# A change to a kernel

A Trainium2 kernel in raw Bass. Each change is traced through the code before it is run; then its result is given, and at the end why.

## The inputs

From the reference program:

~~~python
kernel_name = 'mk_flamingo_gated_d1_seqx_r4_e39b7e'
~~~

The reference program's inputs, by name, type and shape:

~~~text
x: float32 [8, 512, 256]
ctx_1024: float32 [8, 1601, 256]
g_xattn: float32 [1]
g_ffn: float32 [1]
L0_xattn_Wq: float32 [256, 256]
L0_xattn_Wk: float32 [256, 256]
L0_xattn_Wv: float32 [256, 256]
L0_xattn_Wo: float32 [256, 256]
L0_ffn_router_w: float32 [8, 256]
L0_ffn_w1: float32 [8, 256, 1024]
L0_ffn_w2: float32 [8, 1024, 256]
~~~

## The kernel

This version passes the check below. Parts that the changes do not touch are left out, as marked.

~~~python
from contextlib import ExitStack
import numpy as np
import concourse.bass as bass
from concourse import mybir
ALU = mybir.AluOpType
ACT = mybir.ActivationFunctionType
AX = mybir.AxisListType
F32 = mybir.dt.float32
BF16 = mybir.dt.bfloat16
I32 = mybir.dt.int32
U32 = mybir.dt.uint32
SP_ENGINE = mybir.EngineType.SP
DVE_ENGINE = mybir.EngineType.DVE
P = 128
B, N, D = 8, 512, 256
L = 1601
H = 16
DH = D // H
E, HID = 8, 1024
EPS = 1e-5
PLAN_STEPS = 18
KC = D // P
NT = N // P
LT = (L + P - 1) // P
GH = 4
G = H // GH
STEPS = G * LT
UNITS = 2 * STEPS
RING = 4
SLOTS = 3
# ... lines 31 to 34 left out
KCOLS = [(L * i) // KCHUNK for i in range(KCHUNK + 1)]
# ... lines 36 to 38 left out
TOKENS = B * N
ROW = D + 2
BLK = 128
REGION = TOKENS + BLK
SPARE = E * REGION
NBLK = (2 * TOKENS) // BLK + E - 1
HC = HID // P
# ... lines 46 to 69 left out
class Iteration:
    def __init__(self, b, tail=True, cur=True, nxt=True):
        self.b, self.tail, self.cur, self.next = b, tail, cur, nxt
        has = {"tail": tail, "cur": cur, "next": nxt}
        self.first = isinstance(b, int) and b < 0
        self.ahead = nxt and not (isinstance(b, int) and b + 2 >= B)
        self.table = FIRST_FILL_AT if self.first else FILL_AT
        order = [self.table[s] for s in sorted(self.table) if has[self.table[s][0]]]
        self.number = {(name, i): n for n, (_, name, i) in enumerate(order)}
        self.fills = len(order)
        full = len(FILL_AT)
        before = sum(1 for kind, _, _ in FILL_AT.values() if kind == "next")
        first = before + sum(1 for kind, _, _ in FILL_AT.values() if kind != "tail")
        if isinstance(b, int) and b < 1:
            self.base = (0, before)[b + 1]
        elif isinstance(b, int) and b == B:
            self.base = first + full * (B - 2) + full - before
        else:
            self.base = (b - 1) * full + first
    def fill(self, s):
        if s not in self.table:
            return None
        kind, name, i = self.table[s]
        return (name, i) if {"tail": self.tail, "cur": self.cur, "next": self.next}[kind] else None
    def halves(self, s):
        now, after = self.fill(s), self.fill(s + 1)
        if self.first:
            return [(now, (0, 1))] if now else []
        begun = after and after[0] in HALVED and after != ("v", VF - 1)
        assert not (begun and now) or now[0] in HALVED
        if now:
            split = now[0] in HALVED and now != ("v", VF - 1)
            return [(now, (1,) if split else (0, 1))]
        return [(after, (0,))] if begun else []
    def two_banks(self, name, i):
        return self.first and name in ("k", "v") and i % KCHUNK > 0
    def chunk(self, name, i):
        c = i if name == "q" else KC + i
        n = N if name == "q" else KCOLS[i % KCHUNK + 1] - KCOLS[i % KCHUNK]
        return c, (FIRST_ORDER if self.first else ORDER).index(c), n
    def made(self, name, i):
        return self.base + self.number[(name, i)] + 1
def over_batches(eng, run):
    run(Iteration(-1, tail=False, cur=False))
    run(Iteration(0, tail=False))
# ... lines 115 to 121 stand in the diff
def wait_apart(eng, sem, value, passed):
    eng.wait_ge(sem, value)
    eng.sem_inc(passed, 1)
class Chain:
    def __init__(self, eng, sem, before):
        self.eng, self.sem, self.n, self.any = eng, sem, before, False
    def __call__(self, ins):
        self.n, self.any = self.n + 1, True
        ins.then_inc(self.sem, 1)
    def settle(self):
        if self.any:
            self.eng.wait_ge(self.sem, self.n)
def in_turn(chain, steps):
    chain.settle()
# ... lines 136 to 138 left out
def attention_and_routing(nc, ctx, block, keep, x, ctx_t, g_xattn, g_ffn, wq_t, wk_t, wv_t, wo_t, router_t,
                          w1, w2, out, routed, q_parts_dram, k_parts_dram):
    ident, tri, ones, pad_row, plan = (keep[name] for name in ("ident", "tri", "ones", "pad_row", "plan"))
    w1_all, w2_all, pads_in, expert_in = (keep[name] for name in ("w1_all", "w2_all", "pads_in", "expert_in"))
    x_rows = x.rearrange("b (t p) c -> b p t c", p=P)
    out_rows = out[0:TOKENS, :].rearrange("(b t p) c -> b p t c", p=P, t=NT)
    ctx_rows = ctx_t.rearrange("b (k p) l -> b p k l", p=P)
    def sb(name, shape, dt=F32):
        return ctx.enter_context(nc.sbuf_tensor(name, shape, dt))
    def sem(name):
        return ctx.enter_context(nc.semaphore(name))
# ... lines 150 to 162 left out
    x_in, attn = (room[:, i, :].rearrange("p (t c) -> p t c", t=NT) for i in (0, 2))
    x_t, attn_t = (room[:, i, :].rearrange("p (k n) -> p k n", k=KC) for i in (1, 3))
    x2 = sb("x2", [P, NT, D])
    routed_rows = sb("routed_rows", [P, 2, NT, ROW])
    parts = sb("parts", [P, 2, 3, N], BF16)
    resid = sb("resid", [P, 2, N])
    o_acc = sb("o_acc", [P, N])
    row_t = sb("row_t", [P, KC, N])
    projections = sb("projections", [P, 4, KC, D])
    wq_sb, wk_sb, wv_sb, wo_sb = (projections[:, i, :, :] for i in range(4))
    router_sb = sb("router_sb", [P, KC, E])
    gx = sb("gx", [P, 1])
    gf = sb("gf", [P, 1])
    tgx = sb("tgx", [P, 1])
    tgf = sb("tgf", [P, 1])
# ... lines 178 to 180 left out
    rden = sb("rden", [P, NT, GH])
# ... lines 182 to 184 left out
    stats2 = sb("stats2", [P, NT, 6])
    mv2 = sb("mv2", [P, NT, 2])
    rstd2 = sb("rstd2", [P, 2, NT])
    minus_half = sb("minus_half", [P, NT])
    prob = sb("prob", [P, 3, NT, E])
    one_hot = sb("one_hot", [P, 2, NT, E])
    tmp = sb("tmp", [P, 2, NT, E])
    zero = sb("zero", [P, 1])
    top = sb("top", [P, 8, NT])
    chosen = sb("chosen", [P, NT, E])
    seen_at = sb("seen_at", [P, NT, E])
    slot = sb("slot", [P, NT, E])
    region_at = sb("region_at", [P, E])
    first_of = sb("first_of", [P, E])
    token = sb("token", [P, NT])
    place = sb("place", [P, 2, NT], U32)
    seen = sb("seen", [P, E])
# ... lines 202 to 209 left out
    past = sb("past", [P, NBLK, E])
    expert_f = sb("expert_f", [P, NBLK])
    first_f = sb("first_f", [P, NBLK])
    row_f = sb("row_f", [P, NBLK])
    first_parts = under(w2_all, 0, [CHUNKS, 3, N], BF16)
    def parts_of(it, c):
# ... lines 216 to 221 stand in the diff
    weights_in = sem("weights_in")
    wk_in = sem("wk_in")
    gates_in = sem("gates_in")
    constants = sem("constants")
    tanh_ready = sem("tanh_ready")
    dve_setup = sem("dve_setup")
    stack_in = [sem(f"stack_in_{g}") for g in range(G)]
    x_loaded = sem("x_loaded")
    ctx_loaded = sem("ctx_loaded")
    x2_loaded = sem("x2_loaded")
    scores_ready = sem("scores_ready")
    negmax_ready = sem("negmax_ready")
    exp_done = sem("exp_done")
    rz_ready = sem("rz_ready")
    vz_ready = sem("vz_ready")
    pv_done = sem("pv_done")
    acc_taken = sem("acc_taken")
    fill_ready = sem("fill_ready")
    fill_taken = sem("fill_taken")
# ... lines 241 to 243 left out
    parts_stored = [sem(f"parts_stored_{i}") for i in range(2)]
# ... lines 245 to 248 left out
    rden_ready = sem("rden_ready")
    stats2_done = sem("stats2_done")
    mv2_ready = sem("mv2_ready")
    rstd2_step = sem("rstd2_step")
    rows_ready = sem("rows_ready")
    logits_max = sem("logits_max")
    route_exp = sem("route_exp")
    route_step = sem("route_step")
    place_step = sem("place_step")
    rows_out = sem("rows_out")
    x2_stored = sem("x2_stored")
    centred1 = sem("centred1")
    centred2 = sem("centred2")
# ... lines 262 to 277 stand in the diff
        for g_sb, g_in in ((gx, g_xattn), (gf, g_ffn)):
            sp.dma_start(g_sb[:, :], g_in.partition_broadcast(P)).then_inc(gates_in, 16)
        def store_parts(it, c):
            b = it.b
            sp.wait_ge(parts_ready, (b + 1) * CHUNKS + (FIRST_ORDER if it.first else ORDER).index(c) + 1)
            if c < KC:
                sp.dma_start(q_parts_dram[(b + 1) % 2, :, c * P:(c + 1) * P, :].rearrange("s p n -> p s n"),
                             parts_of(it, c)[:, :, :]).then_inc(parts_stored[c % 2], 16)
            else:
                m, i = (c - KC) // KCHUNK, (c - KC) % KCHUNK
                n = KCOLS[i + 1] - KCOLS[i]
                sp.dma_start(k_parts_dram[(b + 1) % 2, :, m * P:(m + 1) * P, KCOLS[i]:KCOLS[i + 1]].rearrange("s p n -> p s n"),
                             parts_of(it, c)[:, :, 0:n]).then_inc(parts_stored[c % 2], 16)
        def load_stacks(b, g):
            for blk in range(BLOCKS):
                rows = slice(blk, P, BLOCKS)
                heads = slice(g * GH * DH, (g + 1) * GH * DH)
                sp.dma_start(q_stack[rows, g, :, :], q_parts_dram[b % 2, Q_PART[blk], heads, :].rearrange(
                    "(h c) n -> c h n", c=DH)).then_inc(stack_in[g], 16)
                sp.dma_start(k_stack[rows, g, :, :], k_parts_dram[b % 2, K_PART[blk], heads, :].rearrange(
                    "(h c) n -> c h n", c=DH)).then_inc(stack_in[g], 16)
        def load_x(it):
            sp.wait_ge(fill_taken, it.made("x_turn", 1))
            sp.dma_start(x_in[:, :, :], x_rows[it.b + 2]).then_inc(x_loaded, 16)
        def load_ctx(it):
            sp.wait_ge(fill_taken, it.made("v", VF - 1))
# ... lines 304 to 322 left out
        def run(it):
            b = it.b
            if it.first:
                first(it)
                return
            if it.cur:
                wait(sp, scores_ready, b * UNITS)
                load_stacks(b, 3)
            if it.next:
                for g in range(G):
                    wait(sp, stack_in[g], b * LOADS)
                for c in ORDER[0:KCHUNK]:
                    store_parts(it, c)
            if it.tail:
                sp.wait_ge(fill_taken, it.made("out_proj", 1))
                sp.dma_start(out_rows[b - 1], x2[:, :, :]).then_inc(x2_stored, 16)
            if it.next:
                for c in ORDER[KCHUNK:2 * KCHUNK]:
                    store_parts(it, c)
            if it.cur:
                if it.tail:
                    wait_apart(sp, x2_stored, b * 16, passed_sp)
                    wait_apart(sp, rows_ready, 2 * b, passed_sp)
                sp.dma_start(x2[:, :, :], x_rows[b]).then_inc(x2_loaded, 16)
            if it.ahead:
                load_x(it)
            if it.next:
                stores = CHUNKS // 2 * 16
                store_parts(it, 0)
                wait_apart(sp, parts_stored[0], (b + 2) * stores, passed_sp)
                wait_apart(sp, parts_stored[1], (b + 2) * stores - 16, passed_sp)
                sp.wait_ge(scores_ready, b * UNITS + 2 * LT)
                load_stacks(b + 1, 0)
                store_parts(it, 1)
                wait_apart(sp, parts_stored[1], (b + 2) * stores, passed_sp)
                for g in range(1, G - 1):
                    sp.wait_ge(scores_ready, b * UNITS + (g + 1) * 2 * LT)
# ... lines 360 to 371 stand in the diff
            at = nc.values_load(plan[0:1, e + 2 * NBLK:e + 2 * NBLK + 1], engines=[SP_ENGINE], min_val=0, max_val=SPARE)
            sp.dma_start(routed[bass.ds(at, BLK), :], pad_row[:, :]).then_inc(pads_in, 16)
        sp.wait_ge(x2_stored, B * 16)
    @block.tensor
    def _(pe):
        pe.wait_ge(constants, 1)
        def fill(it, name, i, halves):
            b = it.b
            spare = bank(it, name, i)
            if 0 not in halves:
                pass
            elif it.two_banks(name, i):
                wait(pe, fill_taken, it.made(name, i) - 2)
            elif name != "logits":
                wait(pe, fill_taken, it.made(name, i) - 1)
            if name == "x_turn":
                pe.wait_ge(xn_ready, 2 * (b + 2))
                for t in range(NT):
                    mm = pe.transpose(spare[:, t * P:(t + 1) * P], x_in[:, t, i * P:(i + 1) * P], ident[:, :])
            elif name == "q":
                if it.first and i == 0:
                    pe.wait_ge(weights_in, N_WEIGHTS * 16)
                for k in halves:
                    mm = pe.matmul(spare[:, :], wq_sb[:, k, i * P:(i + 1) * P], x_t[:, k, :],
                                   start=(k == 0), stop=(k == KC - 1))
            elif name == "k":
# ... lines 398 to 402 left out
                for k in halves:
                    mm = pe.matmul(spare[:, 0:KCOLS[c + 1] - KCOLS[c]], wk_sb[:, k, m * P:(m + 1) * P],
                                   ctx_sb[:, k, KCOLS[c]:KCOLS[c + 1]], start=(k == 0), stop=(k == KC - 1))
            elif name == "v":
                for lt in (2 * i + h for h in halves if 2 * i + h < LT):
                    r = rows_of(lt)
                    for k in range(KC):
                        mm = pe.matmul(spare[0:r, (lt % 2) * D:(lt % 2 + 1) * D], ctx_sb[:, k, lt * P:lt * P + r],
                                       wv_sb[:, k, :], start=(k == 0), stop=(k == KC - 1))
            elif name == "o_turn":
                pe.wait_ge(acc_taken, b * G + i + 1 if i < G - 1 else b * G)
                for t in range(NT):
                    mm = pe.transpose(spare[:, t * P:(t + 1) * P], o_acc[:, t * P:(t + 1) * P], ident[:, :])
            elif name == "attn_turn":
                for t in range(NT):
                    mm = pe.transpose(spare[:, t * P:(t + 1) * P], attn[:, t, i * P:(i + 1) * P], ident[:, :])
            elif name == "out_proj":
                for t in (2 * i + h for h in halves):
                    for k in range(KC):
                        mm = pe.matmul(spare[:, (t % 2) * D:(t % 2 + 1) * D], attn_t[:, k, t * P:(t + 1) * P],
                                       wo_sb[:, k, :], start=(k == 0), stop=(k == KC - 1))
            elif name == "row_turn":
                pe.wait_ge(rows_ready, 2 * b)
                for t in range(NT):
                    mm = pe.transpose(spare[:, t * P:(t + 1) * P], routed_rows[:, 0, t, i * P:(i + 1) * P], ident[:, :])
            elif name == "logits":
                for t in range(NT // 2, NT):
                    for k in range(KC):
                        mm = pe.matmul(spare[:, t * E:(t + 1) * E], row_t[:, k, t * P:(t + 1) * P],
                                       router_sb[:, k, :], start=(k == 0), stop=(k == KC - 1))
            else:
                pe.wait_ge(route_step, b * ROUTE_STEPS)
                pe.matmul(spare[:, 0:NT * E], tri[:, :], chosen[:, :, :], start=True, stop=False)
                mm = pe.matmul(spare[:, 0:NT * E], ones[:, :], seen_at[:, :, :], start=False, stop=True)
# ... lines 437 to 444 left out
        def unit_scores(b, s, p):
# ... lines 446 to 450 left out
            for j in (2 * p, 2 * p + 1):
                r = rows_of(lt)
                mm = pe.matmul(scores[0:r, 2 * (u % SLOTS) + j % 2, :], k_stack[:, g, j, lt * P:lt * P + r],
                               q_stack[:, g, j, :], start=True, stop=True)
            mm.then_inc(scores_ready, 1)
        def weigh(b, s):
            lt = s % LT
            r = rows_of(lt)
            pe.wait_ge(vz_ready, b * STEPS + s + 1)
            if lt == 0:
                wait(pe, acc_taken, b * G + s // LT)
            for j in range(GH):
                mm = pe.matmul(acc[32 * j:32 * j + 32, :], vz[0:r, s % RING, j, :], probs[0:r, s % RING, j, :],
                               start=(lt == 0), stop=(lt == LT - 1))
            mm.then_inc(pv_done, 1)
        def run(it):
            for s in range(STEPS):
                if s == SLOTS // 2 and it.cur and isinstance(it.b, int) and it.b == 0:
                    pe.wait_ge(fill_taken, it.base)
                if it.cur:
                    unit_scores(it.b, s, 0)
                for f, halves in it.halves(s):
                    fill(it, *f, halves)
                if it.tail and s == LOGITS - 1:
                    first_logits(it)
                if it.cur:
                    unit_scores(it.b, s, 1)
                if s >= 2 and it.cur:
# ... lines 479 to 488 stand in the diff
        act.wait_ge(gates_in, 32)
        act.activation(tgx[:, :], gx[:, :], ACT.Tanh).then_inc(tanh_ready, 1)
        act.activation(tgf[:, :], gf[:, :], ACT.Tanh).then_inc(tanh_ready, 1)
        def take(it, name, i):
            b = it.b
            if name in ("q", "k"):
                c, at, n = it.chunk(name, i)
                act.wait_ge(fill_ready, it.made(name, i))
                if not it.first:
                    wait(act, parts_stored[c % 2], ((b + 1) * (CHUNKS // 2) + at // 2) * 16)
                act.activation(parts_of(it, c)[:, 0, 0:n], bank(it, name, i)[:, 0:n], ACT.Copy,
                               scale=D ** -0.5 if name == "q" else 1.0).then_inc(high_ready, 1)
            elif name == "v":
                act.wait_ge(fill_ready, it.made(name, i))
                if i == 0 and (not isinstance(b, int) or b > 0):
                    act.wait_ge(vz_ready, b * STEPS)
                m = min(2, LT - 2 * i)
                r = rows_of(2 * i) if m == 1 else P
                act.copy(v_ones[0:r, (b + 1) % 2, 2 * i:2 * i + m, :, 0:DH],
                         bank(it, name, i)[0:r, 0:m * D].rearrange("p (t h c) -> p t h c", t=m, h=H)).then_inc(fill_taken, 1)
            elif name == "x_turn":
                act.wait_ge(fill_ready, it.made(name, i))
                act.copy(x_t[:, i, :], spare[:, :]).then_inc(fill_taken, 1)
# ... lines 512 to 530 stand in the diff
            for s in range(STEPS):
                if s < STEPS - 1 and it.fill(s) and it.fill(s)[0] != "logits":
                    take(it, *it.fill(s))
                if s == LOGITS + 1 and it.tail:
                    take(it, "logits", 0)
                if not it.cur:
                    continue
                for p in range(2):
                    u = 2 * s + p
                    lt = s % LT
                    r = rows_of(lt)
                    act.wait_ge(negmax_ready, b * UNITS + u + 1)
                    if p == 0:
                        wait(act, pv_done, b * STEPS + s - RING + 1)
                    for j in (2 * p, 2 * p + 1):
                        e = act.activation(probs[0:r, s % RING, j, :], scores[0:r, 2 * (u % SLOTS) + j % 2, :],
                                           ACT.Exp, bias=negmax[0:r, u % 4, j % 2:j % 2 + 1],
                                           accum_out=z[0:r, s % RING, j:j + 1])
                    e.then_inc(exp_done, 1)
# ... lines 550 to 555 stand in the diff
                            (zero[:, :], 0.0), (seen[:, :], 0.0), (ones_e[:, :], 1.0)):
            dve.memset(tile, value).then_inc(dve_setup, 1)
        for e in range(E):
            dve.memset(region_at[:, e:e + 1], float(e * REGION)).then_inc(dve_setup, 1)
            dve.memset(first_of[:, e:e + 1], float(E - e)).then_inc(dve_setup, 1)
        dve.wait_ge(dve_setup, DVE_SETUP)
        dve.wait_ge(tanh_ready, 2)
        dve.wait_ge(constants, 1)
        def bc(ap):
            return ap.unsqueeze(2).to_broadcast([P, NT, E])
        def pick(chain, k, values, free):
            chain(dve.tensor_reduce(top[:, k, :], values, AX.X, ALU.max))
            yield
            chain(dve.tensor_tensor(tmp[:, 0, :, :], values, bc(top[:, k, :]), ALU.is_equal))
            yield
            chain(dve.tensor_tensor(tmp[:, 0, :, :], tmp[:, 0, :, :],
                                    first_of[:, :].unsqueeze(1).to_broadcast([P, NT, E]), ALU.mult))
            yield
            chain(dve.tensor_reduce(top[:, free, :], tmp[:, 0, :, :], AX.X, ALU.max))
            yield
            chain(dve.tensor_tensor(one_hot[:, k, :, :], tmp[:, 0, :, :], bc(top[:, free, :]), ALU.is_equal))
            yield
        def take(it, name, i):
            b = it.b
            dve.wait_ge(fill_ready, it.made(name, i))
            if name in ("attn_turn", "row_turn"):
                to = {"attn_turn": attn_t, "row_turn": row_t}[name]
                dve.tensor_copy(to[:, i, :], spare[:, :]).then_inc(fill_taken, 1)
# ... lines 584 to 660 left out
        def reciprocals(b, s):
            r = rows_of(s % LT)
            dve.wait_ge(exp_done, b * UNITS + 2 * s + 2)
            dve.reciprocal(rz[0:r, s % RING, :], z[0:r, s % RING, :]).then_inc(rz_ready, 1)
# ... lines 665 to 667 left out
        def run(it):
            b = it.b
            for s in range(STEPS):
                for p in range(2):
# ... lines 672 to 688 left out
                    if p == 1 and it.tail and s == OUT:
                        dve.wait_ge(fill_taken, it.made("out_proj", 1))
                    if p == 1 and it.tail and s in (OUT + 1, OUT + 2):
                        for t in range(2 * (s - OUT - 1), 2 * (s - OUT)):
                            dve.bn_stats(stats2[:, t, :], x2[:, t, :]).then_inc(stats2_done, 1)
                    if p == 1 and it.tail and s == OUT + 3:
                        wait_apart(dve, stats2_done, b * NT, passed_dve)
                        for t in range(NT):
                            dve.bn_aggr(mv2[:, t, :], stats2[:, t, :]).then_inc(mv2_ready, 1)
                    if p == 0 and it.next and s in STATS_X:
# ... lines 699 to 701 left out
                        dve.bn_stats(stats1[:, t, :], x_in[:, t, :]).then_inc(stats_done, 1)
                    if p == 1 and it.next and s == CENTRE_X - 1:
                        wait_apart(dve, stats_done, (b + 2) * NT, passed_dve)
                        for t in range(NT):
                            dve.bn_aggr(mv1[:, t, :], stats1[:, t, :]).then_inc(mv_ready, 1)
                    if it.tail and s == ROUTE and p == 0:
                        routing = Chain(dve, route_step, (b - 1) * ROUTE_STEPS)
                        route_steps = route(b, routing)
                    if it.tail and ROUTE <= s < ROUTE + (ROUTE_STEPS + 1) // 2:
                        in_turn(routing, route_steps)
                    if it.tail and s == PLACE and p == 0:
                        routing.settle()
                        placing = Chain(dve, place_step, (b - 1) * PLACE_STEPS)
# ... lines 715 to 721 stand in the diff
            steps.settle()
        dve.wait_ge(counted, 1)
        chain(dve.tensor_copy(count[:, :], acc[:, 0:E]))
        chain(dve.tensor_tensor(pad_at[:, :], count[:, :], region_at[:, :], ALU.add))
        dve.tensor_copy(plan[:, 2 * NBLK:2 * NBLK + E], pad_at[:, :]).then_inc(pads_known, 1)
        chain(dve.tensor_scalar(count_up[:, :], count[:, :], float(BLK - 1), None, ALU.add))
        chain(dve.tensor_scalar(blocks_i[:, :], count_up[:, :], BLK.bit_length() - 1, None, ALU.logical_shift_right))
        chain(dve.tensor_copy(blocks_of[:, :], blocks_i[:, :]))
        chain(dve.tensor_tensor_scan(last_of[:, :], ones_e[:, :], blocks_of[:, :], 0.0, ALU.mult, ALU.add))
        chain(dve.tensor_tensor(past[:, :, :], number[:, :].unsqueeze(2).to_broadcast([P, NBLK, E]),
                                last_of[:, :].unsqueeze(1).to_broadcast([P, NBLK, E]), ALU.is_ge))
        chain(dve.tensor_reduce(expert_f[:, :], past[:, :, :], AX.X, ALU.add))
        chain(dve.tensor_tensor(past[:, :, :], past[:, :, :],
                                blocks_of[:, :].unsqueeze(1).to_broadcast([P, NBLK, E]), ALU.mult))
# ... lines 736 to 746 left out
    def _(pool):
        pool.memset(ident[:, :], 0.0).then_inc(keep["built"], 1)
# ... lines 749 to 774 left out
        def weigh_values(b, s):
            g, lt = s // LT, s % LT
            r = rows_of(lt)
            pool.wait_ge(rz_ready, b * STEPS + s + 1)
            wait(pool, pv_done, b * STEPS + s - RING + 1)
            pool.tensor_tensor(vz[0:r, s % RING, :, 0:DH + 1], v_ones[0:r, b % 2, lt, g * GH:(g + 1) * GH, :],
                               rz[0:r, s % RING, :].unsqueeze(2).to_broadcast([r, GH, DH + 1]),
                               ALU.mult).then_inc(vz_ready, 1)
        def run(it):
            b = it.b
            for s in range(STEPS):
# ... lines 786 to 806 left out
                if it.next and s in (CENTRE_X, CENTRE_X + 1):
                    by_row(ALU.subtract, x_in, x_in, mv1[:, :, 0], s - CENTRE_X).then_inc(centred1, 1)
                if it.next and s in (CENTRE_X + 2, CENTRE_X + 3):
                    pool.wait_ge(centred1, 2 * (b + 2))
                    by_row(ALU.mult, x_in, x_in, rstd1[:, 1, :], s - CENTRE_X - 2).then_inc(xn_ready, 1)
                f = it.fill(s - 1) if s else None
                if f and f[0] in ("q", "k"):
# ... lines 814 to 816 left out
                    pool.tensor_tensor(parts_of(it, c)[:, 2, 0:n], resid[:, at % 2, 0:n], parts_of(it, c)[:, 1, 0:n],
                                       ALU.subtract).then_inc(parts_ready, 1)
                f = it.fill(s)
                if f and f[0] in ("q", "k"):
                    name, i = f
                    c, at, n = it.chunk(name, i)
                    pool.wait_ge(fill_taken, it.made(name, i))
                    pool.tensor_tensor(parts_of(it, c)[:, 1, 0:n], resid[:, at % 2, 0:n], zero[:, 0:1].to_broadcast([P, n]),
                                       ALU.add).then_inc(middle_ready, 1)
                if it.tail and STEPS - 2 * NT <= s:
                    k, t = (s - STEPS + 2 * NT) // NT, (s - STEPS + 2 * NT) % NT
                    if s == STEPS - 2 * NT:
                        pool.wait_ge(rows1_ready, 2 * b)
                        wait_apart(pool, place_step, b * PLACE_STEPS, passed_pool)
# ... lines 831 to 837 stand in the diff
    MIDDLE = NBLK - 5
    BANKS = HC * BLK // 512
    HB = HC // BANKS
    assert MIDDLE % 2 == 0 and BLK == P
    def sb(name, shape, dt=F32):
        return ctx.enter_context(nc.sbuf_tensor(name, shape, dt))
    def sem(name):
        return ctx.enter_context(nc.semaphore(name))
    rows = keep["parts"][:, :, :, :].rearrange("p s k n -> p (s k n)").bitcast(F32)[:, 0:2 * ROW].rearrange("p (s c) -> p s c", s=2)
    w1_sb = keep["q_stack"][:, :, :, :].rearrange("p g j n -> p (g j n)").bitcast(F32).rearrange("p (s c) -> p s c", s=2)
    w2_sb = keep["room"][:, :, :].rearrange("p (s i) c -> p s (i c)", s=2)
    hidden = keep["projections"][:, :, :, :].rearrange("p (s i) k c -> p s (i k c)", s=2)
    rows_t, result = (keep["row_t"][:, i, :].rearrange("p (s c) -> p s c", s=2) for i in range(2))
# ... lines 851 to 876 left out
    def _(sp):
# ... lines 878 to 892 left out
    def _(pe):
        def turn(j, slot):
            pe.wait_ge(rows_in[slot], (j // 2 + 1) * 16)
            wait(pe, rows_taken, j)
            for k in range(KC):
                mm = pe.transpose(ps_rows[:, k * BLK:(k + 1) * BLK], rows[:, slot, k * P:(k + 1) * P], ident[:, :])
            mm.then_inc(turned, 1)
        def first(j, slot):
# ... lines 901 to 903 left out
            for h in range(HC):
                for k in range(KC):
                    mm = pe.matmul(ps_hidden[:, slot * BANKS + h // HB, (h % HB) * BLK:(h % HB + 1) * BLK],
                                   w1_sb[:, slot, k * HID + h * P:k * HID + (h + 1) * P],
                                   rows_t[:, slot, k * BLK:(k + 1) * BLK], start=(k == 0), stop=(k == KC - 1))
                if h % HB == HB - 1:
                    mm.then_inc(hidden_ready, 1)
        def second(j, slot):
            pe.wait_ge(w2_ready, j + 1)
            wait(pe, scaled, j - 1)
            for h in range(HC):
                if h % HB == 0:
                    pe.wait_ge(gelu_done, j * BANKS + h // HB + 1)
                mm = pe.matmul(ps_y[:, slot, 0:D], hidden[:, slot, h * BLK:(h + 1) * BLK],
                               w2_sb[:, slot, h * D:(h + 1) * D], start=(h == 0), stop=(h == HC - 1))
            mm.then_inc(y_ready, 1)
        def run(j, slot, last):
            first(j, slot)
# ... lines 922 to 929 stand in the diff
        over_blocks(pe, run)
        second(NBLK - 1, (NBLK - 1) % 2)
    @block.scalar
    def _(act):
        def run(j, slot, last):
            for q in range(BANKS):
                act.wait_ge(hidden_ready, j * BANKS + q + 1)
                if q == 0:
                    wait(act, y_ready, j - 1)
                act.activation(hidden[:, slot, q * 512:(q + 1) * 512], ps_hidden[:, slot * BANKS + q, :],
                               ACT.Gelu).then_inc(gelu_done, 1)
        run(0, 0, False)
        over_blocks(act, run)
    @block.vector
    def _(dve):
# ... lines 945 to 948 left out
        def take_w1(j, slot, e):
            wait(dve, hidden_ready, (j - 1) * BANKS)
            dve.tensor_copy(w1_sb[:, slot, :], w1_all[:, bass.ds(e * (KC * HID), KC * HID)]).then_inc(w1_ready, 1)
        def take_w2(j, slot, e):
            wait(dve, y_ready, j - 1)
            dve.tensor_copy(w2_sb[:, slot, :], w2_all[:, bass.ds(e * (HC * D), HC * D)]).then_inc(w2_ready, 1)
# ... lines 955 to 967 left out
        def run(j, slot, last):
            if not last:
                e = expert(j + 1)
                take_w1(j + 1, 1 - slot, e)
            take_gates(j, slot)
            if not last:
                take_rows(j + 1, 1 - slot)
            scale(j - 1, 1 - slot)
            if not last:
                take_w2(j + 1, 1 - slot, e)
# ... lines 978 to 989 left out
    def _(pool):
# ... lines 991 to 995 left out
        def add(j, slot):
# ... lines 997 to 1005 left out
def flamingo_block(nc, x, ctx_t, g_xattn, g_ffn, wq_t, wk_t, wv_t, wo_t, router_t, w1, w2, out):
    routed = nc.dram_tensor("routed", (SPARE + BLK, ROW), F32, kind="Internal").ap()
    q_parts_dram = nc.dram_tensor("q_parts", (2, 3, D, N), BF16, kind="Internal").ap()
    k_parts_dram = nc.dram_tensor("k_parts", (2, 3, D, L), BF16, kind="Internal").ap()
    with ExitStack() as ctx:
        keep = {name: ctx.enter_context(nc.sbuf_tensor(name, [P, n], dt))
# ... lines 1012 to 1014 left out
        for name in ("built", "pads_in"):
            keep[name] = ctx.enter_context(nc.semaphore(name))
        keep["expert_in"] = [ctx.enter_context(nc.semaphore(f"expert_in_{e}")) for e in range(E)]
# ... lines 1018 to 1048 left out
~~~

## The check

Each version is built for the chip and then run in the instruction-level simulator with its race detector on. The run must end, and the outputs must be finite and agree with the reference within bounds. A version can fail by a data race, a semaphore race, a deadlock, NaN or inf, wrong values, a read of memory that it has not written, or a refusal by the build. The simulator fills memory that was never written with NaN and refuses most reads of bytes that still belong to an earlier tile. The race detector takes semaphore waits and drains, with what follows from them, as order. Queue order serves between TensorE's matmuls and transposes, except in the row-tile case below; on another engine it does not order a compute instruction's write after an earlier compute instruction's read, whatever the distance. It also counts as data races, when nothing orders them, two engines on one PSUM bank and 32-partition quadrant, reads included; two matmuls from different row tiles of one tiling mode into one bank and quadrant; and two Pool instructions in which different Q7 cores both read or both write the same 16 partitions, the cores being counted from each operand's start partition. A wait on an engine's compute instruction covers its earlier compute instructions. Most reads of SBUF or PSUM bytes last written under another tensor's name are refused, padding included.

## Change 1, to the kernel above

~~~diff
--- before.py
+++ after.py
@@ -115,7 +115,6 @@
     for b in range(1, B - 1):
         run(Iteration(b))
     run(Iteration(B - 1, nxt=False))
-    run(Iteration(B, cur=False, nxt=False))
 def wait(eng, sem, value):
     if not (isinstance(value, int) and value <= 0):
         eng.wait_ge(sem, value)
@@ -216,6 +215,8 @@
         return first_parts[:, c] if it.first else parts[:, c % 2]
     def bank(it, name, i):
         return scores[:, 2 * SLOTS - 1, :] if it.first and name in ("k", "v") and i % 2 else spare
+    half_tiles = [range(2 * half, 2 * half + 2) for half in range(2)]
+    half_cols = [slice(half * N // 2, (half + 1) * N // 2) for half in range(2)]
     scores = ctx.enter_context(nc.psum_tensor("scores", [P, 2 * SLOTS, N], F32))
     acc = ctx.enter_context(nc.psum_tensor("acc", [P, N], F32))
     spare = ctx.enter_context(nc.psum_tensor("spare", [P, N], F32))
@@ -262,16 +263,30 @@
     rows1_ready = sem("rows1_ready")
     counted = sem("counted")
     plan_step = sem("plan_step")
+    last_o_turned = sem("last_o_turned")
+    last_attn_ready = sem("last_attn_ready")
+    last_attn_turned = sem("last_attn_turned")
+    last_attn_copied = sem("last_attn_copied")
+    last_projected = sem("last_projected")
+    last_x2_ready = sem("last_x2_ready")
+    last_rows_turned = sem("last_rows_turned")
+    last_row_t_by_act = sem("last_row_t_by_act")
+    last_row_t_by_dve = sem("last_row_t_by_dve")
+    last_logits_ready = sem("last_logits_ready")
+    last_logits_shifted = sem("last_logits_shifted")
+    last_route_step = sem("last_route_step")
+    last_chosen = sem("last_chosen")
+    last_prefixed = sem("last_prefixed")
+    last_placed = sem("last_placed")
     pads_known = sem("pads_known")
     keep.update(room=room, projections=projections, q_stack=q_stack, parts=parts, row_t=row_t, scores=scores, spare=spare,
-                plan_step=plan_step, rows_out=rows_out, x2_stored=x2_stored, fill_taken=fill_taken, parts_stored=parts_stored)
+                plan_step=plan_step, rows_out=rows_out, x2_stored=x2_stored, last_placed=last_placed)
     passed_sp, passed_dve, passed_pool = (sem(f"passed_{e}") for e in ("sp", "dve", "pool"))
     ROUTE_STEPS, PLACE_STEPS = 25, 6
     DVE_SETUP = 6 + 2 * E
     def load_w1(eng, e):
         eng.dma_start(w1_all[:, e * KC * HID:(e + 1) * KC * HID].rearrange("p (k h) -> p k h", k=KC),
                       w1[e].rearrange("(k p) h -> p k h", p=P)).then_inc(expert_in[e], 16)
-    EARLY_W1 = (G - 1) * (GH * L // 2) // (KC * HID)
     N_WEIGHTS = 4
     @block.sync
     def _(sp):
@@ -360,12 +375,21 @@
                     load_stacks(b + 1, g)
             if it.ahead:
                 load_ctx(it)
-            if isinstance(b, int) and b == B - 1:
-                for e in range(EARLY_W1):
-                    groups = -(-(e + 1) * KC * HID // (GH * L // 2))
-                    sp.wait_ge(scores_ready, b * UNITS + groups * 2 * LT)
-                    load_w1(sp, e)
+        def last():
+            b = B - 1
+            for e in range(E):
+                groups = min(G, -(-(e + 1) * KC * HID // (GH * L // 2)))
+                sp.wait_ge(scores_ready, b * UNITS + groups * 2 * LT)
+                load_w1(sp, e)
+            sp.wait_ge(vz_ready, B * STEPS)
+            sp.wait_ge(pv_done, B * STEPS)
+            for e in range(E):
+                sp.dma_start(w2_all[:, e * HC * D:(e + 1) * HC * D].rearrange("p (k c) -> p k c", k=HC),
+                             w2[e].rearrange("(k p) c -> p k c", p=P)).then_inc(expert_in[e], 16)
+            sp.wait_ge(last_x2_ready, NT)
+            sp.dma_start(out_rows[b], x2[:, :, :]).then_inc(x2_stored, 16)
         over_batches(sp, run)
+        last()
         sp.dma_start(routed[SPARE:SPARE + BLK, :], pad_row[:, :]).then_inc(pads_in, 16)
         sp.wait_ge(pads_known, 1)
         for e in range(E):
@@ -479,10 +503,63 @@
                     weigh(it.b, s - 2)
                 if s < 2 and it.tail:
                     weigh(it.b - 1, STEPS + s - 2)
+        def last():
+            b = B - 1
+            fills = Iteration(b, nxt=False)
+            def project(t, k):
+                return pe.matmul(scores[:, 2 + (t + 2) % NT, 0:D], attn_t[:, k, t * P:(t + 1) * P], wo_sb[:, k, :],
+                                 start=(k == 0), stop=(k == KC - 1))
+            weigh(b, STEPS - 2)
+            pe.wait_ge(fill_taken, fills.base + fills.fills)
+            pe.wait_ge(exp_done, B * UNITS - 2)
+            for t in half_tiles[0]:
+                project(t, 0)
+            weigh(b, STEPS - 1)
+            pe.wait_ge(exp_done, B * UNITS)
+            for t in half_tiles[1]:
+                project(t, 0)
+            for half in range(2):
+                pe.wait_ge(acc_taken, B * G + half)
+                for t in half_tiles[half]:
+                    mm = pe.transpose(scores[:, half, t * P:(t + 1) * P], o_acc[:, t * P:(t + 1) * P], ident[:, :])
+                mm.then_inc(last_o_turned, 1)
+            for half in range(2):
+                pe.wait_ge(last_attn_ready, half + 1)
+                for t in half_tiles[half]:
+                    mm = pe.transpose(scores[:, half, t * P:(t + 1) * P], attn[:, t, P:2 * P], ident[:, :])
+                mm.then_inc(last_attn_turned, 1)
+            for half in range(2):
+                pe.wait_ge(last_attn_copied, half + 1)
+                for t in half_tiles[half]:
+                    project(t, 1).then_inc(last_projected, 1)
+            for half in range(2):
+                pe.wait_ge(rows_ready, 2 * b + half + 1)
+                for k in range(KC):
+                    for t in half_tiles[half]:
+                        mm = pe.transpose(scores[:, 2 * half + k, t * P:(t + 1) * P], routed_rows[:, 0, t, k * P:(k + 1) * P], ident[:, :])
+                    mm.then_inc(last_rows_turned, 1)
+            for half in range(2):
+                pe.wait_ge(last_row_t_by_act, 2 + half)
+                if half == 1:
+                    pe.wait_ge(last_row_t_by_dve, 1)
+                for t in half_tiles[half]:
+                    for k in range(KC):
+                        mm = pe.matmul(spare[:, t * E:(t + 1) * E], row_t[:, k, t * P:(t + 1) * P],
+                                       router_sb[:, k, :], start=(k == 0), stop=(k == KC - 1))
+            mm.then_inc(last_logits_ready, 1)
+            pe.wait_ge(last_chosen, 1)
+            pe.matmul(spare[:, 0:NT * E], tri[:, :], chosen[:, :, :], start=True, stop=False)
+            pe.matmul(spare[:, 0:NT * E], ones[:, :], seen[:, :].unsqueeze(1).to_broadcast([P, NT, E]), start=False, stop=False)
+            for t in range(NT - 1):
+                mm = pe.matmul(spare[:, (t + 1) * E:NT * E], ones[:, :],
+                               chosen[:, t, :].unsqueeze(1).to_broadcast([P, NT - 1 - t, E]), start=False, stop=(t == NT - 2))
+            mm.then_inc(last_prefixed, 1)
+            pe.matmul(acc[:, 0:E], ones[:, :], seen[:, :], start=True, stop=False)
+            for t in range(NT):
+                mm = pe.matmul(acc[:, 0:E], ones[:, :], chosen[:, t, :], start=False, stop=(t == NT - 1))
+            mm.then_inc(counted, 1)
         over_batches(pe, run)
-        pe.wait_ge(acc_taken, B * G)
-        pe.wait_ge(route_step, B * ROUTE_STEPS)
-        pe.matmul(acc[:, 0:E], ones[:, :], seen[:, :], start=True, stop=True).then_inc(counted, 1)
+        last()
     @block.scalar
     def _(act):
         act.wait_ge(dve_setup, DVE_SETUP)
@@ -512,19 +589,17 @@
             elif name == "logits":
                 act.wait_ge(fill_taken, it.made("logits", 0))
                 act.activation(prob[:, 1, :, :], prob[:, 0, :, :], ACT.Exp).then_inc(route_exp, 1)
-        def load_experts():
-            act.wait_ge(scores_ready, B * UNITS)
-            act.wait_ge(vz_ready, B * STEPS)
-            act.wait_ge(pv_done, B * STEPS)
-            for e in range(E):
-                if e >= EARLY_W1:
-                    load_w1(act, e)
-                act.dma_start(w2_all[:, e * HC * D:(e + 1) * HC * D].rearrange("p (k c) -> p k c", k=HC),
-                              w2[e].rearrange("(k p) c -> p k c", p=P)).then_inc(expert_in[e], 16)
+        def last():
+            for half in range(2):
+                act.wait_ge(last_attn_turned, half + 1)
+                act.copy(attn_t[:, 1, half_cols[half]], scores[:, half, half_cols[half]]).then_inc(last_attn_copied, 1)
+            for half, k in ((0, 0), (0, 1), (1, 0)):
+                act.wait_ge(last_rows_turned, 2 * half + k + 1)
+                act.copy(row_t[:, k, half_cols[half]], scores[:, 2 * half + k, half_cols[half]]).then_inc(last_row_t_by_act, 1)
+            act.wait_ge(last_logits_shifted, 1)
+            act.activation(prob[:, 1, :, :], prob[:, 0, :, :], ACT.Exp).then_inc(route_exp, 1)
         def run(it):
             b = it.b
-            if isinstance(b, int) and b == B:
-                load_experts()
             if isinstance(b, int) and b == 0:
                 for half in range(2):
                     act.wait_ge(parts_stored[half], CHUNKS // 2 * 16)
@@ -550,6 +625,7 @@
                 if s == STEPS - 1 and it.fill(s):
                     take(it, *it.fill(s))
         over_batches(act, run)
+        last()
     @block.vector
     def _(dve):
         for tile, value in ((v_ones[:, :, :, :, DH], 1.0), (vz[:, :, :, :], 0.0), (minus_half[:, :], -0.5),
@@ -715,7 +791,77 @@
                         place_steps = place_rows(it, placing)
                     if it.tail and PLACE <= s < PLACE + PLACE_STEPS // 2:
                         in_turn(placing, place_steps)
+        def last():
+            b = B - 1
+            reciprocals(b, STEPS - 1)
+            dve.wait_ge(pv_done, B * STEPS)
+            for cols in half_cols:
+                dve.tensor_copy(o_acc[:, cols], acc[:, cols]).then_inc(acc_taken, 1)
+            for half in range(2):
+                turned_o = scores[:, half, :].rearrange("p (t j c) -> p t j c", t=NT, j=GH)
+                tiles = slice(2 * half, 2 * half + 2)
+                dve.wait_ge(last_o_turned, half + 1)
+                dve.reciprocal(rden[:, tiles, :], turned_o[:, tiles, :, DH]).then_inc(rden_ready, 1)
+                dve.wait_ge(rden_ready, B * G + half)
+                dve.tensor_tensor(attn[:, tiles, (G - 1) * GH * DH:].rearrange("p t (j c) -> p t j c", j=GH),
+                                  turned_o[:, tiles, :, 0:DH], rden[:, tiles, :].unsqueeze(3).to_broadcast([P, 2, GH, DH]),
+                                  ALU.mult).then_inc(last_attn_ready, 1)
+            dve.wait_ge(x2_loaded, B * 16)
+            for half in range(2):
+                for t in half_tiles[half]:
+                    dve.wait_ge(last_projected, t + 1)
+                    dve.scalar_tensor_tensor(out=x2[:, t, :], in0=scores[:, 2 + (t + 2) % NT, 0:D], scalar=tgx[:, 0:1],
+                                             in1=x2[:, t, :], op0=ALU.mult, op1=ALU.add).then_inc(last_x2_ready, 1)
+                for t in half_tiles[half]:
+                    dve.wait_ge(last_x2_ready, t + 1)
+                    dve.bn_stats(stats2[:, t, :], x2[:, t, :]).then_inc(stats2_done, 1)
+                for t in half_tiles[half]:
+                    dve.wait_ge(stats2_done, b * NT + t + 1)
+                    dve.bn_aggr(mv2[:, t, :], stats2[:, t, :]).then_inc(mv2_ready, 1)
+            dve.wait_ge(rows_out, b * 2 * NT * 16 + 16)
+            for half in range(2):
+                dve.wait_ge(rstd2_step, 2 * (b + half + 1))
+                for t in half_tiles[half]:
+                    row = dve.tensor_scalar(routed_rows[:, 0, t, 0:D], x2[:, t, :], mv2[:, t, 0:1], rstd2[:, 1, t:t + 1],
+                                            ALU.subtract, ALU.mult)
+                row.then_inc(rows_ready, 1)
+            dve.wait_ge(last_rows_turned, 4)
+            dve.tensor_copy(row_t[:, 1, half_cols[1]], scores[:, 3, half_cols[1]]).then_inc(last_row_t_by_dve, 1)
+            logits = spare[:, 0:NT * E].rearrange("p (t e) -> p t e", t=NT)
+            dve.wait_ge(last_logits_ready, 1)
+            dve.tensor_reduce(top[:, 7, :], logits, AX.X, ALU.max).then_inc(logits_max, 1)
+            dve.wait_ge(logits_max, B)
+            dve.tensor_tensor(prob[:, 0, :, :], logits, bc(top[:, 7, :]), ALU.subtract).then_inc(last_logits_shifted, 1)
+            routing = Chain(dve, last_route_step, 0)
+            def chain(ins):
+                routing(ins)
+                routing.settle()
+            dve.wait_ge(route_exp, B)
+            chain(dve.tensor_reduce(top[:, 6, :], prob[:, 1, :, :], AX.X, ALU.add))
+            chain(dve.reciprocal(top[:, 7, :], top[:, 6, :]))
+            chain(dve.tensor_tensor(prob[:, 0, :, :], prob[:, 1, :, :], bc(top[:, 7, :]), ALU.mult))
+            for _ in pick(chain, 0, prob[:, 0, :, :], 2):
+                pass
+            chain(dve.scalar_tensor_tensor(out=prob[:, 2, :, :], in0=one_hot[:, 0, :, :], scalar=-2.0, in1=prob[:, 0, :, :],
+                                           op0=ALU.mult, op1=ALU.add))
+            for _ in pick(chain, 1, prob[:, 2, :, :], 3):
+                pass
+            dve.tensor_tensor(chosen[:, :, :], one_hot[:, 0, :, :], one_hot[:, 1, :, :], ALU.add).then_inc(last_chosen, 1)
+            chain(dve.tensor_tensor(top[:, 6, :], top[:, 0, :], top[:, 1, :], ALU.add))
+            chain(dve.reciprocal(top[:, 7, :], top[:, 6, :]))
+            chain(dve.tensor_scalar(top[:, 7, :], top[:, 7, :], tgf[:, 0:1], None, ALU.mult))
+            chain(dve.tensor_tensor(routed_rows[:, :, :, D], top[:, 0:2, :],
+                                    top[:, 7, :].unsqueeze(1).to_broadcast([P, 2, NT]), ALU.mult))
+            chain(dve.tensor_copy(routed_rows[:, :, :, D + 1].bitcast(U32),
+                                  token[:, :].unsqueeze(1).to_broadcast([P, 2, NT])))
+            dve.wait_ge(last_prefixed, 1)
+            chain(dve.tensor_tensor(slot[:, :, :], logits, region_at[:, :].unsqueeze(1).to_broadcast([P, NT, E]), ALU.add))
+            chain(dve.tensor_tensor(tmp[:, :, :, :], slot[:, :, :].unsqueeze(1).to_broadcast([P, 2, NT, E]),
+                                    one_hot[:, :, :, :], ALU.mult))
+            chain(dve.tensor_reduce(top[:, 6:8, :], tmp[:, :, :, :], AX.X, ALU.add))
+            dve.tensor_copy(place[:, :, :], top[:, 6:8, :]).then_inc(last_placed, 1)
         over_batches(dve, run)
+        last()
         steps = Chain(dve, plan_step, 0)
         def chain(ins):
             steps(ins)
@@ -831,7 +977,28 @@
                     pool.indirect_dma_start(
                         out=routed, out_offset=bass.IndirectOffsetOnAxis(place[:, k, t:t + 1], 0),
                         in_=routed_rows[:, k, t, :], in_offset=None).then_inc(rows_out, 16)
+        def last():
+            b = B - 1
+            weigh_values(b, STEPS - 1)
+            for half in range(2):
+                tiles = slice(2 * half, 2 * half + 2)
+                pool.wait_ge(mv2_ready, b * NT + 2 * (half + 1))
+                pool.tensor_scalar(rstd2[:, 0, tiles], mv2[:, tiles, 1], EPS, None, ALU.add).then_inc(rstd2_step, 1)
+                pool.wait_ge(rstd2_step, 2 * (b + half) + 1)
+                pool.tensor_tensor(rstd2[:, 1, tiles], rstd2[:, 0, tiles], minus_half[:, tiles], ALU.pow).then_inc(rstd2_step, 1)
+            for half in range(2):
+                tiles = slice(2 * half, 2 * half + 2)
+                pool.wait_ge(rows_ready, 2 * b + half + 1)
+                pool.tensor_copy(routed_rows[:, 1, tiles, 0:D], routed_rows[:, 0, tiles, 0:D]).then_inc(rows1_ready, 1)
+            pool.wait_ge(rows1_ready, 2 * B)
+            pool.wait_ge(last_placed, 1)
+            for k in range(2):
+                for t in range(NT):
+                    pool.indirect_dma_start(
+                        out=routed, out_offset=bass.IndirectOffsetOnAxis(place[:, k, t:t + 1], 0),
+                        in_=routed_rows[:, k, t, :], in_offset=None).then_inc(rows_out, 16)
         over_batches(pool, run)
+        last()
 def experts(nc, ctx, block, keep, routed, out):
     ident, plan, w1_all, w2_all = (keep[name] for name in ("ident", "plan", "w1_all", "w2_all"))
     pads_in, expert_in = keep["pads_in"], keep["expert_in"]
@@ -922,8 +1089,7 @@
             if not last:
                 turn(j + 1, 1 - slot)
             second(j - 1, 1 - slot)
-        last = Iteration(B, cur=False, nxt=False)
-        pe.wait_ge(keep["fill_taken"], last.base + last.fills)
+        pe.wait_ge(keep["last_placed"], 1)
         turn(0, 0)
         first(0, 0)
         turn(1, 1)
~~~

### Trace

1. Hunks in order.
 - `over_batches`: drops `Iteration(B, cur=False, nxt=False)`.
 - Adds `half_tiles` (0,1 / 2,3) and `half_cols` (0:256 / 256:512).
 - Adds 15 `last_*` semaphores; `keep` loses `fill_taken` and `parts_stored`, gains `last_placed`; `EARLY_W1` goes.
 - SP `last`: all w1 and w2 loads, then the store of `x2`.
 - PE `last`: final weighs, projection in scores banks 2..5, transposes in banks 0..3, logits and prefix in `spare`, counts in `acc`.
 - ACT `last`: copies into `attn_t`, `row_t`, and the Exp; `load_experts` goes.
 - DVE `last`: normalisation, `x2`, statistics, rows, routing, places.
 - Pool `last`: final `vz`, `rstd2`, second row copy, scatters.
 - Experts' PE waits `last_placed` instead of `fill_taken`.

2. Does the removed iteration leave a fill count open? Iteration 7 has `fills.base + fills.fills` as its last fill number, since `made` is base + number + 1. The removed iteration's base was `first + full*6 + full - before`, the same number. PE's wait is met by iteration 7 alone. Whether `attn_turn` 0 is a "cur" fill stands in the left-out table; PE's `last` transposes only `attn[:, t, P:2 * P]`, so it relies on that.

3. PE start. The run weighs up to s-2 = 49; `last` weighs 50 and 51. Units 101, 102, 103 use banks (4,5), (0,1), (2,3). `exp_done` >= B*UNITS-2 frees 4,5, and `project(0,0)`, `project(1,0)` go to 2+(t+2)%4 = 4 and 5. After `exp_done` B*UNITS, tiles 2 and 3 go to banks 2 and 3. Each open group owns one bank, and the transposes that follow use banks 0 and 1, so no start flag clears a partial sum. The Trainium skill's PSUM page makes the zero region one bank per quadrant, so this holds.

4. Counts on `acc_taken`: iteration 7 leaves 8*4-1 = 31; two half copies make 32 and 33; PE waits 32 and 33. `rden_ready` likewise goes 31 to 32, 33, and DVE waits `B * G + half`. Is `o_acc` rewritten under an old read? DVE waits `pv_done` B*STEPS, and PE's weigh 51 stands behind the group-2 transpose and the full fill wait. The same chain orders DVE's older reads of `rden`, `stats2` and `top` before their rewrites.

5. Bank sharing while both halves run. PE writes bank 1 while DVE reads `turned_o` in bank 0. PE overwrites bank 0 only after `last_attn_ready` 1, when DVE is on bank 1. ACT reads bank 0 after `last_attn_turned` 1 while PE works in bank 1, itself guarded by `last_attn_ready` 2. The row transposes into banks 0,1 follow `last_attn_copied` 2. Those into banks 2,3 follow `rows_ready` 2b+2 = 16, after DVE has read every projected tile. No bank is shared at one time.

6. `x2`: SP has loaded eight times, so `x2_loaded` 128 is reachable. Tile 0 is read from bank 4 after `last_projected` 1 while PE is in bank 5. `last_x2_ready` t+1 orders `bn_stats`; `stats2_done` 28+t+1 orders `bn_aggr`. The SP store waits 4, and nobody writes `x2` later. `x2_stored` becomes 7+1 = 8 stores, matching `B * 16`.

7. Pool: `mv2_ready` 30 and 32; `rstd2_step` starts at 14, pow waits 15 and 17, DVE waits 16 and 18. `rows1_ready` reaches 16 = 2*B. If Pool made the earlier `rows_ready` increments, they precede DVE's through earlier batches' fills and `rstd2_step`. All counts close, given two steps per earlier batch.

8. `dve.wait_ge(rows_out, b * 2 * NT * 16 + 16)`: b = 7 gives 896+16 = 912. The printed scatters of batches 0..6 give 56*16 = 896. Is there one more 16? If not, DVE waits on scatters that wait for DVE, a hang. Pool's setup (749 to 774) and part of its run are left out; an extra DMA there, such as one setup scatter on this semaphore, would give the constant. The deciding line is left out. The constant is written separately from the batch product, which fits such a DMA; it remains the largest open point. With it, 912 means all earlier scatters have landed, so rewriting `routed_rows` and `place` is safe.

9. Row copies: `last_rows_turned` counts 1..4 for (0,0), (0,1), (1,0), (1,1). ACT takes banks 0, 1, 2 and DVE bank 3. PE waits 2 for half 0, then 3 plus DVE's 1 for half 1. `spare` is free after the fill wait. Logit groups close one after another, so later starts only clear finished bits.

10. Routing. `logits_max` and `route_exp` reach 8. Each `chain` call settles at once, so same-engine reads are ordered. `last_chosen` follows both reads of the logits, so PE's overwrite of `spare` is safe. Prefix: tri*chosen + ones*seen, then chosen[t] onto columns (t+1)*8:32, that is 24, 16, 8 wide. Tile 3 gets tiles 0,1,2. No matmul with `stop=True` writes columns 0:8; the Trainium skill's PSUM page says the last flag has no effect on hardware, which leaves the simulator open. `counted` sums `seen` and four tiles into `acc`, already copied. Whether `token` and `seen` are already advanced for batch 7 stands in left-out route lines; nothing printed contradicts it.

11. `place` is written after a settled chain; `last_placed` covers the gate and token columns too. Pool waits it and `rows1_ready` before the scatters. Both are met.

12. SP loads. `k_stack` holds 16*1601 bf16 = 12808 fp32 of the 16384 in `w1_all`. Groups for e = 0..7 are 1,2,2,3,4,4,4,4. Experts 6 and 7 write past it after only `scores_ready` B*UNITS, where the old code also waited `vz_ready` and `pv_done`. A race follows only if something still live, such as `v_ones`, sits in the remaining 14304 bytes. That layout is left out; `ctx_sb` (12808 bytes) would fit and is dead by then. `first_parts` under `w2_all`, with ACT's batch-0 wait on `parts_stored`, is consistent with `probs` lying there, and w2 keeps both waits.

13. Experts: PE's `last_placed` covers DVE's reads of `scores` and `spare`, and ACT's reads came before it through `route_exp`. `parts` was drained by SP's `parts_stored` waits in iteration 6. `room` and `row_t` are rewritten by DVE after `last_prefixed`. Left-out uses of the dropped `keep` names cannot be checked.

14. Weighing. Every printed count and bank pair closes. Two points rest on unseen lines: the extra 16 on `rows_out`, a certain hang if absent, and the tail of `w1_all`, a possible race. The riskiest printed access is projection into banks 4,5 while exponentials still run, closed by `pe.wait_ge(exp_done, B * UNITS - 2)`. The forecast is a pass, with a hang as the main alternative.

Verdict before the run: it passes the check (chance of passing: 69 in 100).

### Result

The version passed the check. It also gave the right result on a Trainium2 chip.

## Why change 1 passed

A near version failed with a data race:

~~~text
PsumBankConflict: PSUM bank conflict (core 0): Activation READ(acc) and the earlier DVE READ(acc) both use PSUM bank 6, partitions 0-31, and nothing orders them: the earlier instruction is DVE instruction #1845 and engine Activation is only synchronized with DVE instructions through #1844.
Prior Instruction I-13908 : DVE TensorCopy wait:S[pv_done]>=416 out=[dt.float32@o_acc_set:[[512, 128], [1, 256]]] in=[dt.float32@acc_set:[[512, 128], [1, 256]]]  update:S[acc_taken]++1
Current Instruction I-10189 : ACT TensorCopy wait:S[pv_done]>=416 out=[dt.float32@o_acc_set+256:[[512, 128], [1, 256]]] in=[dt.float32@acc_set+256:[[512, 128], [1, 256]]]  update:S[last_o_copied]++1
~~~

From that version to this one (the hunks that bear on the fault; 2 others are left out):

~~~diff
--- before.py
+++ after.py
@@ -264,5 +264,4 @@
     counted = sem("counted")
     plan_step = sem("plan_step")
-    last_o_copied = sem("last_o_copied")
     last_o_turned = sem("last_o_turned")
     last_attn_ready = sem("last_attn_ready")
@@ -521,15 +520,12 @@
                 project(t, 0)
             for half in range(2):
-                if half == 0:
-                    pe.wait_ge(acc_taken, B * G)
-                else:
-                    pe.wait_ge(last_o_copied, 1)
+                pe.wait_ge(acc_taken, B * G + half)
                 for t in half_tiles[half]:
-                    mm = pe.transpose(scores[:, 0, t * P:(t + 1) * P], o_acc[:, t * P:(t + 1) * P], ident[:, :])
+                    mm = pe.transpose(scores[:, half, t * P:(t + 1) * P], o_acc[:, t * P:(t + 1) * P], ident[:, :])
                 mm.then_inc(last_o_turned, 1)
             for half in range(2):
                 pe.wait_ge(last_attn_ready, half + 1)
                 for t in half_tiles[half]:
-                    mm = pe.transpose(scores[:, 1, t * P:(t + 1) * P], attn[:, t, P:2 * P], ident[:, :])
+                    mm = pe.transpose(scores[:, half, t * P:(t + 1) * P], attn[:, t, P:2 * P], ident[:, :])
                 mm.then_inc(last_attn_turned, 1)
             for half in range(2):
@@ -595,12 +591,10 @@
                 act.activation(prob[:, 1, :, :], prob[:, 0, :, :], ACT.Exp).then_inc(route_exp, 1)
         def last():
-            act.wait_ge(pv_done, B * STEPS)
-            act.copy(o_acc[:, half_cols[1]], acc[:, half_cols[1]]).then_inc(last_o_copied, 1)
             for half in range(2):
                 act.wait_ge(last_attn_turned, half + 1)
-                act.copy(attn_t[:, 1, half_cols[half]], scores[:, 1, half_cols[half]]).then_inc(last_attn_copied, 1)
+                act.copy(attn_t[:, 1, half_cols[half]], scores[:, half, half_cols[half]]).then_inc(last_attn_copied, 1)
             for half, k in ((0, 0), (0, 1), (1, 0)):
                 act.wait_ge(last_rows_turned, 2 * half + k + 1)
-                act.copy(row_t[:, k, half_cols[half]], scores[:, k, half_cols[half]]).then_inc(last_row_t_by_act, 1)
+                act.copy(row_t[:, k, half_cols[half]], scores[:, 2 * half + k, half_cols[half]]).then_inc(last_row_t_by_act, 1)
             act.wait_ge(last_logits_shifted, 1)
             act.activation(prob[:, 1, :, :], prob[:, 0, :, :], ACT.Exp).then_inc(route_exp, 1)
@@ -802,7 +796,8 @@
             reciprocals(b, STEPS - 1)
             dve.wait_ge(pv_done, B * STEPS)
-            dve.tensor_copy(o_acc[:, half_cols[0]], acc[:, half_cols[0]]).then_inc(acc_taken, 1)
-            turned_o = scores[:, 0, :].rearrange("p (t j c) -> p t j c", t=NT, j=GH)
+            for cols in half_cols:
+                dve.tensor_copy(o_acc[:, cols], acc[:, cols]).then_inc(acc_taken, 1)
             for half in range(2):
+                turned_o = scores[:, half, :].rearrange("p (t j c) -> p t j c", t=NT, j=GH)
                 tiles = slice(2 * half, 2 * half + 2)
                 dve.wait_ge(last_o_turned, half + 1)
~~~

The place that could most easily break is the split copy of `acc` and the banks its halves use next. In the near version ACT copied `half_cols[1]` of `acc` and DVE copied `half_cols[0]`. Both were released by the same `pv_done` >= 416 (8*52), with no wait between them. The message names exactly that pair: ACT I-10189 and DVE I-13908, both reading bank 6, partitions 0-31.

The deciding rule is in the message, and the Trainium skill's PSUM page agrees. Two engines on one bank and quadrant collide even when both read and their columns are disjoint.

Here `for cols in half_cols:` puts both copies on DVE, each incrementing `acc_taken`. PE waits `B * G + half`, that is 32 and 33, and DVE is the only engine reading `acc` at that point. PE's later counting matmuls into `acc` come after `last_chosen`, which DVE signals after both copies.

The bank index changed as well. The near version transposed half 1 into bank 0 with only `last_o_copied` before it, while DVE could still be reading half 0 there. That is a likely second conflict, which the run does not show. `scores[:, half, ...]` puts the halves in banks 0 and 1, and bank 0 is written again only after `last_attn_ready` 1. The version also gave the right result on the chip; the near version on a chip: not run.

The trace in hindsight. The forecast was right. Step 5 decided it, with step 4's counts of 32 and 33 on `acc_taken`. Recounted, step 10 is incomplete: only the last prefix matmul has `stop=True`, and it writes columns 24:32, so no matmul with `stop=True` writes columns 8:24 either, not only 0:8. The conclusion of that step stands. Step 14 picked the projection into banks 4 and 5 as the riskiest access and passed over the `acc` copies. Step 4 counted those copies without asking which engines read bank 6 together.

The pass settles step 8: 912 is reachable, so a further 16 beyond the printed 896 reaches `rows_out`, on a line not printed. It also settles step 12 for the simulator: the early loads of experts 6 and 7 raced with nothing. What lies in those 14304 bytes remains unprinted, and `ctx_sb` there was a guess. Steps 2, 7, 10 and 13 also leaned on left-out lines.

To carry over. When a PSUM tile's evacuation or transposes are split into halves to overlap engines, list for each bank and quadrant every engine that touches it, reads included. Where different engines touch one bank and quadrant, require a wait between them, one engine for both halves, or a separate bank or quadrant per half, because disjoint columns do not help.
